# Second landing buffer for the block-transposed pairs of the attention tail, with the half-step schedule and end-of-projection order retimed around it

A Trainium2 kernel in raw Bass, reviewed for correctness before it was run.

## The reference

~~~python
import numpy as np
import jax
import jax.numpy as jnp
def _softmax(x, axis=-1):
    return jax.nn.softmax(x, axis=axis)
def _gelu(x):
    return jax.nn.gelu(x, approximate=True)
def _silu(x):
    return jax.nn.silu(x)
def _sigmoid(x):
    return jax.nn.sigmoid(x)
def _layernorm(x, axis=-1, eps=1e-05):
    m = jnp.mean(x, axis=axis, keepdims=True)
    v = jnp.var(x, axis=axis, keepdims=True)
    return (x - m) / jnp.sqrt(v + eps)
def _scatter_add(tgt, idx, src, axis=0):
    return tgt.at[idx].add(src)
def _segment_sum(src, seg, n):
    return jax.ops.segment_sum(src, seg, n)
kernel_name = 'mk_flamingo_gated_d1_seqx_r4_f0c29f'
def setup_inputs(seed: int=0):
    np.random.seed(seed)
    _w = jnp.asarray
    def _rec_inputs():
        import jax
        import jax.numpy as jnp
        _rk = jax.random.key(seed)
        x = 7.22e-05 + 1 * jax.random.normal(jax.random.fold_in(_rk, 1), (64, 128, 512), jnp.float32)
        _lenS = 128 - jax.random.randint(jax.random.fold_in(_rk, 7), (64,), 0, max(1, 128 // 4) + 1, jnp.int32)
        _lenS2 = 128 - jax.random.randint(jax.random.fold_in(_rk, 8), (64,), 0, max(1, 128 // 4) + 1, jnp.int32)
        _ctx_2048P = jax.random.normal(jax.random.fold_in(_rk, 11), (64, 16, 512), jnp.float32)
        _ctx_2048c = jax.random.dirichlet(jax.random.fold_in(_rk, 511), 0.3 * jnp.ones((16,), jnp.float32), (64, 128))
        _ctx_2048t = jnp.einsum('bsk,bkd->bsd', _ctx_2048c, _ctx_2048P)
        _ctx_2048t = _ctx_2048t * jax.lax.rsqrt(jnp.mean(jnp.square(_ctx_2048t)) + 1e-12) * 0.953939
        ctx_2048 = 4.13588e-05 + 0.999923 * (_ctx_2048t + 0.3 * jax.random.normal(jax.random.fold_in(_rk, 611), (64, 128, 512), jnp.float32))
        _g = jax.random.normal(jax.random.fold_in(_rk, 9001), (2, 1), jnp.float32)
        _g = jnp.sign(_g) * jnp.maximum(jnp.abs(_g), 1.0) + (_g == 0) * 1.0
        g_xattn = _g[0]
        g_ffn = _g[1]
        return (x, ctx_2048, g_xattn, g_ffn)
    x, ctx_2048, g_xattn, g_ffn = _rec_inputs()
    def _L0_xattn_setup():
        import jax, jax.numpy as jnp
        import numpy as np
        B, S, DIM, HD = (4, 256, 512, 128)
        H = DIM // HD
        GN_EPS = 0.001
        def _decay_masks(n_heads, seq_len):
            gam = 1.0 - 2.0 ** (-5.0 - jnp.arange(n_heads, dtype=jnp.float32))
            idx = jnp.arange(seq_len, dtype=jnp.float32)
            expo = idx[None, :] - idx[:, None]
            D = jnp.where(expo[None, :, :] <= 0, gam[:, None, None] ** expo[None, :, :], 0.0)
            return D / jnp.sqrt(D.sum(axis=-1))[:, None, :]
        key = jax.random.key(seed)
        ks = jax.random.split(key, 8)
        x = jax.random.normal(ks[0], (B, S, DIM), dtype=jnp.float32)
        k = jax.random.normal(ks[1], (B, S, DIM), dtype=jnp.float32)
        v = jax.random.normal(ks[2], (B, S, DIM), dtype=jnp.float32)
        Wh = jax.random.normal(ks[3], (H, HD, HD), dtype=jnp.float32) / np.sqrt(HD)
        wg_w = jax.random.normal(ks[4], (DIM, DIM), dtype=jnp.float32) / np.sqrt(DIM)
        wo_w = jax.random.normal(ks[5], (DIM, DIM), dtype=jnp.float32) / np.sqrt(DIM)
        gn_gamma = jnp.ones((DIM,), dtype=jnp.float32)
        gn_beta = jnp.zeros((DIM,), dtype=jnp.float32)
        return {'x': x, 'k': k, 'v': v, 'Wh': Wh, 'wg_w': wg_w, 'wo_w': wo_w, 'gn_gamma': gn_gamma, 'gn_beta': gn_beta}
    _L0_xattn_all = _L0_xattn_setup()
    _L0_xattn_in = {k: v for k, v in _L0_xattn_all.items() if k in ('Wh', 'wg_w', 'wo_w', 'gn_gamma', 'gn_beta')}
    del _L0_xattn_all
    def _L0_ffn_setup():
        import jax, jax.numpy as jnp
        import numpy as np
        HIDDEN = 512
        INTER = 1408
        B, S = (2, 512)
        def _ternary(key, shape):
            return jax.random.randint(key, shape, -1, 2).astype(jnp.float32)
        key = jax.random.key(seed)
        ks = jax.random.split(key, 7)
        x = jax.random.normal(ks[0], (B, S, HIDDEN), dtype=jnp.float32)
        gate_w = _ternary(ks[1], (INTER, HIDDEN))
        up_w = _ternary(ks[2], (INTER, HIDDEN))
        down_w = _ternary(ks[3], (HIDDEN, INTER))
        gate_s = jax.random.uniform(ks[4], (INTER,), minval=0.01, maxval=0.1, dtype=jnp.float32)
        up_s = jax.random.uniform(ks[5], (INTER,), minval=0.01, maxval=0.1, dtype=jnp.float32)
        down_s = jax.random.uniform(ks[6], (HIDDEN,), minval=0.01, maxval=0.1, dtype=jnp.float32)
        return {'x': x, 'gate_w': gate_w, 'up_w': up_w, 'down_w': down_w, 'gate_s': gate_s, 'up_s': up_s, 'down_s': down_s}
    _L0_ffn_all = _L0_ffn_setup()
    _L0_ffn_in = {k: v for k, v in _L0_ffn_all.items() if k in ('gate_w', 'up_w', 'down_w', 'gate_s', 'up_s', 'down_s')}
    del _L0_ffn_all
    return {'x': x, 'ctx_2048': ctx_2048, 'g_xattn': g_xattn, 'g_ffn': g_ffn, 'L0_xattn_Wh': _L0_xattn_in['Wh'], 'L0_xattn_wg_w': _L0_xattn_in['wg_w'], 'L0_xattn_wo_w': _L0_xattn_in['wo_w'], 'L0_xattn_gn_gamma': _L0_xattn_in['gn_gamma'], 'L0_xattn_gn_beta': _L0_xattn_in['gn_beta'], 'L0_ffn_gate_w': _L0_ffn_in['gate_w'], 'L0_ffn_up_w': _L0_ffn_in['up_w'], 'L0_ffn_down_w': _L0_ffn_in['down_w'], 'L0_ffn_gate_s': _L0_ffn_in['gate_s'], 'L0_ffn_up_s': _L0_ffn_in['up_s'], 'L0_ffn_down_s': _L0_ffn_in['down_s']}
def reference(x, ctx_2048, g_xattn, g_ffn, L0_xattn_Wh, L0_xattn_wg_w, L0_xattn_wo_w, L0_xattn_gn_gamma, L0_xattn_gn_beta, L0_ffn_gate_w, L0_ffn_up_w, L0_ffn_down_w, L0_ffn_gate_s, L0_ffn_up_s, L0_ffn_down_s):
    import jax
    import jax.numpy as jnp
    def _L0_xattn_ref(x, k, v, Wh, wg_w, wo_w, gn_gamma, gn_beta):
        import jax, jax.numpy as jnp
        import numpy as np
        B, S, DIM, HD = (4, 256, 512, 128)
        H = DIM // HD
        GN_EPS = 0.001
        def _decay_masks(n_heads, seq_len):
            gam = 1.0 - 2.0 ** (-5.0 - jnp.arange(n_heads, dtype=jnp.float32))
            idx = jnp.arange(seq_len, dtype=jnp.float32)
            expo = idx[None, :] - idx[:, None]
            D = jnp.where(expo[None, :, :] <= 0, gam[:, None, None] ** expo[None, :, :], 0.0)
            return D / jnp.sqrt(D.sum(axis=-1))[:, None, :]
        b, s, dim = x.shape
        h, hd, _ = Wh.shape
        xh = x.reshape(b, s, h, hd)
        kh = k.reshape(b, s, h, hd)
        vh = v.reshape(b, s, h, hd)
        Q = jnp.einsum('bshd,hde->bshe', xh, Wh)
        K = jnp.einsum('bshd,hde->bshe', kh, Wh)
        V = jnp.einsum('bshd,hde->bshe', vh, Wh)
        scores = jnp.einsum('bshe,bthe->bhst', Q, K) / jnp.sqrt(jnp.float32(hd))
        Dn = _decay_masks(h, s)
        masked = scores * Dn[None, :, :, :]
        A = jnp.maximum(jnp.abs(masked.sum(axis=0)), 1.0)
        O = jnp.einsum('hst,bthe->bshe', A, V).reshape(b, s, dim)
        mu = O.mean(axis=-1, keepdims=True)
        var = O.var(axis=-1, keepdims=True)
        Y = (O - mu) / jnp.sqrt(var + GN_EPS) * gn_gamma + gn_beta
        W = jax.nn.relu(x @ wg_w)
        return W * Y @ wo_w
    def _L0_ffn_ref(x, gate_w, up_w, down_w, gate_s, up_s, down_s):
        import jax, jax.numpy as jnp
        import numpy as np
        HIDDEN = 512
        INTER = 1408
        B, S = (2, 512)
        def _ternary(key, shape):
            return jax.random.randint(key, shape, -1, 2).astype(jnp.float32)
        b, s, h = x.shape
        xf = x.reshape(b * s, h)
        g = jnp.einsum('th,ih->ti', xf, gate_w) * gate_s
        u = jnp.einsum('th,ih->ti', xf, up_w) * up_s
        hdn = jax.nn.silu(g) * u
        out = jnp.einsum('ti,hi->th', hdn, down_w) * down_s
        return out.reshape(b, s, -1)
    x = x + jnp.tanh(g_xattn[0]) * _L0_xattn_ref(_layernorm(x, axis=-1), ctx_2048, ctx_2048, L0_xattn_Wh, L0_xattn_wg_w, L0_xattn_wo_w, L0_xattn_gn_gamma, L0_xattn_gn_beta)
    x = x + jnp.tanh(g_ffn[0]) * _L0_ffn_ref(_layernorm(x, axis=-1), L0_ffn_gate_w, L0_ffn_up_w, L0_ffn_down_w, L0_ffn_gate_s, L0_ffn_up_s, L0_ffn_down_s)
    return x
_drawn_inputs = setup_inputs
def setup_inputs(seed=0):
    import zlib
    import numpy as np
    out = dict(_drawn_inputs(seed))
    spreads = {'L0_xattn_gn_gamma': (1.0, 0.2), 'L0_xattn_gn_beta': (0.0, 0.1)}
    factors = {}
    for name, (base, spread) in spreads.items():
        noise = np.random.default_rng([zlib.crc32(name.encode()), seed]).standard_normal(out[name].shape)
        drawn = base * np.exp(spread * noise) if base else spread * noise
        out[name] = jnp.asarray(drawn.astype(out[name].dtype))
    for name, factor in factors.items():
        out[name] = (out[name] * factor).astype(out[name].dtype)
    return out
~~~

## The kernel before

This version passed the check below.

Parts that the change does not touch are left out, as marked.

~~~python
import numpy as np
import concourse.bass as bass
from concourse import mybir
from contextlib import ExitStack
B, S, D, H, HD, NI = 64, 128, 512, 4, 128, 11
INTER = NI * 128
NG = B // 4
LATE = B - 6
NS = 6
NP = (NG - NS) // 2
UP = 256.0
SEMAPHORES = (
    ["xt0", "xt1", "xt2", "whr", "whr2", "wgr0", "wgr1", "wgr2", "wgr3", "cols", "rows", "dec", "wor", "dld", "outb", "lowld", "vld"]
    + [f"xl{i}" for i in range(4)]
    + [f"{name}{i}" for name in ("ct", "vst", "wst", "wl", "xa", "x1s", "res", "out") for i in range(2)]
    + ["wys", "wyl", "x2s", "x2l"]
    + ["sres", "wld0", "wld1"]
    + ["ones", "eps", "rs", "rs2", "cthi", "ctlo", "sadd", "p15"]
    + ["wq0", "wq1", "wq2", "sst", "gst"]
    + ["p1", "p2", "p3", "p4", "p5", "p6", "p7", "p1c", "p5c", "sa", "sb", "oph", "hsh"]
    + ["sand", "opt", "opl", "oplp", "hsl", "u2", "c12", "c21", "c22", "ha", "hb"]
    + ["G", "tbx", "tbw", "tb2", "z", "v", "w", "lows", "o", "wo", "gm", "um", "dn"]
# ... lines 23 to 32 left out
            self.seen[name] = value
            self.engine.wait_ge(self.s[name], value)
RSTDS = 4 + B // 2 - 2
def xm(u, i):
    return 4 * u - 4 + i + 1
def xsplit(u, i):
    return 2 * u - 4 + i + 1
def ctl(g, h):
    return 4 * g + h - 1
HALVES = dict(o=0, stats=0, rstd=0, v_hi=1, normal=2, v_lo=2, blocks=3, v_load=3, y_out=4, y_in=7, w_load=8, affine=10, mul=11,
              x_again=11, hi=12, lo=12, wo=14, x1=14, rstd2=14, norm2=16, blocks2=17, x2_out=18)
SECOND = dict(blocks=0, y_out=1, y_in=4, w_load=4, affine=8, mul=9, x_again=9, hi=10, lo=10, wo=14, x1=14, rstd2=14, norm2=16,
              blocks2=17, x2_out=18)
def half_of(q, event):
    if q == 2:
        return SECOND.get(event, -1)
    if q == 3:
        return 3 + HALVES[event] + (2 if HALVES[event] >= 6 else 0)
    return 5 * (q - 4) + 10 + HALVES[event]
def pairs_at(event, half):
    return [q for q in range(2, B // 2) if half_of(q, event) == half]
def residues(of, j=0):
    return {"gate": 8, "down": 14, "sums": 15 + j}[of]
PARTS = [(0, 0, 5), (1, 0, 5), (0, 5, 9), (1, 5, 9), (0, 9, NI), (1, 9, NI)] + [(i, *part) for i in range(2, 8) for part in ((0, 5), (5, NI))]
def parts_with(m, i, unit):
    n = [k for k, (tile, first, end) in enumerate(PARTS) if tile == i and first <= unit < end][0]
    return len(PARTS) * m + n + 1
def slot_free(p, n):
# ... lines 61 to 65 left out
def gated_layer(nc, x, x_t, ctx_t, wh, wh_t, wg, wo, gate_t, up_t, down_t, cols, rows, decay, eye, out):
    f32, f32r, u32, i32 = mybir.dt.float32, mybir.dt.float32r, mybir.dt.uint32, mybir.dt.int32
    f16, bf16, u16 = mybir.dt.float16, mybir.dt.bfloat16, mybir.dt.uint16
    ALU = mybir.AluOpType
    ACT = mybir.ActivationFunctionType
    AX = mybir.AxisListType
    stack = ExitStack()
    with stack:
        def sb(name, shape, dt=f32):
            return stack.enter_context(nc.sbuf_tensor(name, shape, dt))
# ... lines 76 to 82 left out
        def placed(name, shape, dt=f32):
            at[name] = -(-nc.sbuf_base // 32) * 32
            return sb(name, shape, dt)
        def over(name, base, kib, shape, dt=f32):
            return nc.alloc_sbuf_tensor_at(name, shape, dt, offset=at[base] + int(1024 * kib))
        gate = placed("gate", [128, 4, INTER])
# ... lines 89 to 111 left out
        whs = part(32, 128, q=2, h=4)
        zt = part(36, 512, q=2, h=4)
        ct = [[part(52 + 16 * b + 8 * i, 512, h=4) for i in range(2)] for b in range(2)]
        def wh_and_z(q, h, b):
            at = 8192 + 512 * q + 128 * h
            apart = 1024 + 1536 * q + 384 * h + 128 * b
            return reg[:, at:at + 2 * apart].rearrange("p (a n) -> p a n", a=2)[:, :, 0:128]
        hid = [[over(f"hid{i}{m}", "reg", (m if m < 4 else m + 4 if m < 8 else m + 8, 20 + m)[i], [128, 512], f16)[:, :] for m in range(NI)]
               for i in range(2)]
        down_first = over("down_first", "reg", 33, [128, NI, 512], bf16)
        vs_later = [part(52 + 4 * i, 512, b=2) for i in range(2)]
        x2t = [over(f"x2t{i}", "reg", 68 + 8 * i, [128, 4, 512], f16) for i in range(2)]
        wos = [[over(f"wos{i}{k}", "reg", 4 + 8 * i + k, [128, 512], f16)[:, :] for k in range(4)] for i in range(2)]
        vs_first = [part(36 + 4 * i, 512, b=2) for i in range(2)]
        wyt_first = [over(f"wyt_first{i}", "reg", 32 + 2 * i, [128, 4, 128], f16) for i in range(2)]
        xr = placed("xr", [128, 8, 512])
        xn = placed("xn", [128, 2, 512])
        tmp = sb("tmp", [128, 4, 512])
        raw = placed("raw", [128, 4, 512])
# ... lines 131 to 177 left out
        ps = [stack.enter_context(nc.psum_tensor(f"ps{i}", [128, 4, 2, 128], f32)) for i in range(2)]
        banks = [p[:, 2 * i:2 * i + 2, :, :].rearrange("p a b n -> p (a b n)") for p in ps for i in range(2)]
        po = stack.enter_context(nc.psum_tensor("po", [128, 2, 2, 256], f32))
        ptb = stack.enter_context(nc.psum_tensor("ptb", [128, 4, 128], f32))
        pyb = stack.enter_context(nc.psum_tensor("pyb", [128, 512], f32))
        pz = [po[:, i, :, :].rearrange("p a n -> p (a n)") for i in range(2)]
        v_s = nc.dram_tensor("v_scratch", [128, B, D], f32, kind="Internal").ap()
        w_s = nc.dram_tensor("w_scratch", [NG, 128, 4, 512], f32, kind="Internal").ap()
        wy_s = nc.dram_tensor("wy_scratch", [2, 2, 128, D], f32, kind="Internal").ap()
        x2_s = nc.dram_tensor("x2_scratch", [B // 2, 2, 128, D], f32, kind="Internal").ap()
        ws_s = nc.dram_tensor("ws_scratch", [NI, 128, 2, 7, 128], f32, kind="Internal").ap()
        top_s = nc.dram_tensor("top_scratch", [128, 6], f32, kind="Internal").ap()
        x1_s = nc.dram_tensor("x1_scratch", [128, B, D], f32, kind="Internal").ap()
# ... lines 191 to 236 left out
        def wyt_of(t):
            if t in (1, 3):
                return wyt_first
            return [w[:, :, 128 * (t % 2):128 * (t % 2) + 128] for w in wyt]
        def wt_of(q):
            return xbuf[:, :, :].rearrange("p t (k n) -> p (t k) n", n=256) if q == 1 else raw[:, 2:4, :].rearrange("p t (k n) -> p (t k) n", n=256)
        def tile_of(pair, t):
            return pair[:, :, 128 * (t % 2):128 * (t % 2) + 128]
        def wo_from(k):
            return up[:, 1 + 2 * (k // 2), 512 * (k % 2):512 * (k % 2) + 512]
        def x2_pair(q, i):
            return x2t[i][:, :, 256 * (q % 2):256 * (q % 2) + 256]
        s = {name: stack.enter_context(nc.semaphore(f"s_{name}")) for name in SEMAPHORES}
        block = stack.enter_context(nc.Block())
        @block.sync
        def _(e):
            p = Program(e, s)
            def x_load(q):
                p.wait_ge(*(("mv", 2 * q - 2) if q >= 4 else ("xn", 2 * q - 2)))
                e.dma_start(xr[:, 2 * q % 4:2 * q % 4 + 2, :], x_v[:, 2 * q:2 * q + 2, :]).then_inc(s[f"xl{q % 4}"], 16)
# ... lines 257 to 279 left out
            def low_load(c, half):
# ... lines 281 to 283 left out
                e.dma_start(stg[:, :], down_flat[:, at:at + 704]).then_inc(s["lowld"], 16)
            def v_load(q):
                if q:
                    p.wait_ge("vlo", q)
                else:
                    p.wait_ge("ctlo", ctl(NG - 1, 1))
                p.wait_ge("vst0", 16 * (q + 1))
                p.wait_ge("vst1", 16 * (q + 1))
                e.dma_start(raw[:, 0:2, :], v_s[:, 2 * q:2 * q + 2, :]).then_inc(s["vld"], 16)
            def w_load(q):
                if q == 0:
                    p.wait_ge("ctlo", ctl(NG - 1, 3))
                elif q == 1:
                    p.wait_ge("sst", 64)
# ... lines 298 to 330 left out
            def out_store(q):
                p.wait_ge("of", 2 * q + 2)
                e.dma_start(out_v[:, 2 * q:2 * q + 2, :], xr[:, 4 + 2 * (q % 2):6 + 2 * (q % 2), :]).then_inc(s[f"out{q % 2}"], 16)
            def y_out(q):
                p.wait_ge("wyb", 2 * q - 2)
                if q > 3:
                    p.wait_ge("wyl", 64 * (q - 3))
                e.dma_start(wy_s[q % 2].rearrange("t p n -> p t n"), tbuf).then_inc(s["wys"], 16)
            def x2_out(q):
                p.wait_ge("x2b", 2 * q - 2)
                e.dma_start(x2_s[q].rearrange("t p n -> p t n"), xbuf[:, :, :]).then_inc(s["x2s"], 16)
            def sums_store(u):
                k, half = divmod(u, 2)
# ... lines 344 to 368 left out
            def pair_in(q):
                p.wait_ge("x2s", 16 * (q - 1))
                if q < 2 * NS + 4:
                    p.wait_ge("wo", B)
                else:
                    p.wait_ge("opl", 5 * ((q - 2 * NS) // 4))
                to = fb if q % 4 < 2 else fa
                blocks_in(x2_s[q], to[:, q % 2, :, :], "x2l")
            def blocks_in(scratch, dst, name):
                src = scratch.rearrange("t (u r) (c a j) -> a r c (t u) j", u=4, c=4, a=4)
                for a in range(4):
                    to = dst[32 * a:32 * a + 32, :, :].rearrange("r c (x j) -> r c x j", j=32)
                    e.dma_start(to, src[a]).then_inc(s[name], 16)
            def y_in(q):
                p.wait_ge("wys", 16 * (q - 1))
                p.wait_ge(*(("wm", q + 2) if q > 2 else ("wm", 4)))
                blocks_in(wy_s[q % 2], turned[0], "wyl")
            def x2_in(q):
                p.wait_ge("x2s", 16 * (q - 1))
                if q > 2:
                    p.wait_ge("tb2e", q + 2)
                blocks_in(x2_s[q], turned[1], "x2l")
            e.dma_start(xr[:, 0, :], x_v[:, 0, :]).then_inc(s["xt0"], 16)
            e.dma_start(xr[:, 1, :], x_v[:, 1, :]).then_inc(s["xl0"], 16)
            e.dma_start(ident[:, :], eye).then_inc(s["xt2"], 16)
            e.dma_start(xr[:, 2, :], x_v[:, 2, :]).then_inc(s["xt1"], 16)
            e.dma_start(xr[:, 3, :], x_v[:, 3, :]).then_inc(s["xl1"], 16)
            e.dma_start(wh_first[0], wh_t.rearrange("h e d -> e h d")).then_inc(s["whr"], 16)
            for k in range(4):
                e.dma_start(tmp[:, k, :], wg[128 * k:128 * k + 128, :]).then_inc(s[f"wgr{k}"], 16)
            ct_load(0, 1)
# ... lines 400 to 472 left out
            for g in range(NS):
                for step in range(15):
# ... lines 475 to 477 left out
                    if step == 4:
                        residual(2 * g)
                        residual(2 * g + 1)
                    if n >= 14 and n <= 74 and (n - 14) % 12 == 0:
                        c = (n - 14) // 12
                        weights_copy((G1, G2, U2)[c // 2], c % 2)
                    for half in (2 * n, 2 * n + 1):
                        for q in pairs_at("x2_out", half):
                            x2_out(q)
                            x1_store(q)
                        for q in pairs_at("y_out", half):
                            y_out(q)
                        for q in pairs_at("v_load", half):
                            if 2 < q < B // 2 - 2:
                                v_load(q + 2)
                        for q in pairs_at("y_in", half):
                            y_in(q)
                        for q in pairs_at("w_load", half):
                            w_load(q)
                        for q in pairs_at("x_again", half):
                            x_again(q)
                    if g == 0 and step == 1:
                        x1_store(0)
                        x1_store(1)
                    if g + 1 < NS and step == (9 if g else 10):
                        x2_in(2 * g + 2)
                    if g + 1 < NS and step == (12 if g else 13):
                        x2_in(2 * g + 3)
                    if g == NS - 1:
                        if step == 5:
                            for q in range(4):
                                pair_in(2 * NS + q)
                        if step in (8, 9, 10):
                            weights_in(step - 8)
                    if step == 13:
                        out_store(2 * g)
            out_store(2 * NS - 1)
            for m in range(NP):
                q = 2 * NS + 4 * m
# ... lines 517 to 542 left out
        def _(e):
            p = Program(e, s)
            def xt_hi(t):
                p.wait_ge("tbx", t + 1)
                e.copy(xt_to(t, 0), bank_x(t)).then_inc(s["tbxh"])
            def x_hi(u, half):
                p.wait_ge("xn", xm(u, 2 + half))
                if half == 0 and u % 2 == 0:
                    p.wait_ge("w", 2 * u - 4)
                e.copy(unit_to(u, 0, half), unit(u, half)).then_inc(s["tbxh"])
            def ct_hi(g, h):
                p.wait_ge(f"ct{h // 2}", 16 * (g + 1))
                if g >= 2:
                    p.wait_ge("v", 4 * g - 4)
                e.copy(ct[g % 2][0][:, h, :], raw[:, h, :]).then_inc(s["cthf"])
            def z_hi(n):
                p.wait_ge("z", n + 1)
                e.copy(zt[:, 0, n % 4, :], pz[n % 2]).then_inc(s["zhi"])
            def ct_first(h):
                p.wait_ge(f"ct{h // 2}", 16)
                e.copy(ct[0][0][:, h, :], raw[:, h, :]).then_inc(s["cthf"])
            def wh_square():
                p.wait_ge("whr", 16)
# ... lines 566 to 573 left out
            def v_out(t):
# ... lines 575 to 577 left out
                else:
                    p.wait_ge("scaledlo", 4 + t)
                e.copy(tmp[:, 2 + t % 2, :].rearrange("p (h n) -> p h n", h=4), ps[t % 2][:, :, 0, :]).then_inc(s["vev"])
            def w_out(t):
                p.wait_ge("w", t + 1)
# ... lines 583 to 590 left out
            def w_store(t):
                p.wait_ge("wev", t + 1)
                e.dma_start(w_s[t // 4, :, t % 4, :], tmp[:, t % 2, :]).then_inc(s[f"wst{t % 2}"], 16)
            def v_hi(q):
                p.wait_ge("vld", 16 * (q + 1))
                if q == 0:
# ... lines 597 to 599 left out
                else:
                    p.wait_ge("o", q - 1 if q < 4 else q)
                e.copy(vs_of(q)[0], raw[:, 0:2, :]).then_inc(s["vhi"])
            def wo_sum(k):
                p.wait_ge("wor", 64)
# ... lines 605 to 608 left out
            def y_normal(t):
# ... lines 610 to 616 left out
                e.activation(nbuf[:, t % 2, :].rearrange("p (a n) -> p a n", a=2), po[:, :, t % 2, :], ACT.Identity,
                             bias=nm[:, t % 8:t % 8 + 1], scale=rs[:, t % 8:t % 8 + 1]).then_inc(s["nr"])
            def affine(dst, src):
                for k in range(4):
                    last = e.activation(dst[:, k, :], src[:, k, :], ACT.Identity, bias=gb[:, 1, k:k + 1], scale=gb[:, 0, k:k + 1])
                last.then_inc(s["aff"])
            def y_affine(t):
                p.wait_ge("inv", 5)
                p.wait_ge("tbw", t + 1)
                if t >= 2:
                    p.wait_ge("wm", t - 1)
                affine(tile_of(turned[0], t), bank_y(t))
            def y_pair_affine(q):
                p.wait_ge("wyl", 64 * (q - 1))
                affine(turned[0], turned[0])
            def wy_hi(t):
                p.wait_ge("wm", t + 1)
                if t == 1:
                    p.wait_ge("v", B)
                elif t:
                    p.wait_ge("wo", t - 1)
                e.copy(wyt_of(t)[0][:, :, :], tile_of(wt_of(t // 2), t)).then_inc(s["tbwh"])
            def norm2_pair(q):
                for t in (2 * q, 2 * q + 1):
# ... lines 641 to 647 left out
            def x2_hi(t):
                p.wait_ge("tb2", t + 1)
                e.copy(x2_to(t, 0), bank_y(t)).then_inc(s["tb2h"])
            def wy_pair_hi(q):
                p.wait_ge("wm", q + 3)
                p.wait_ge("wo", 2 * q if q > 2 else 3)
                e.copy(wyt[0][:, :, :], wt_of(q)).then_inc(s["tbwh"])
            def x2_pair_hi(q):
                p.wait_ge("x2l", 64 * (q - 1))
                p.wait_ge("um", 11 * (q // 2))
                e.copy(x2_pair(q, 0), turned[1][:, :, :]).then_inc(s["tb2h"])
            def hidden_hi(m):
                p.wait_ge("h", m + 1)
                if m == 0:
                    p.wait_ge("w", B)
                e.copy(hid[0][m % 11], tmp[:, m % 3, :]).then_inc(s["hhi"])
            def operand_hi(m, k):
                o = (A1, B2, A2, T1, T2, T3, T4)[k]
                if k == 0 and m == 0:
                    p.wait_ge("um", NI * NS)
                elif k == 0:
                    p.wait_ge("p4", NI * m)
                if k == 0:
                    p.wait_ge("x2l", 64 * (2 * NS + 4 * m + 2))
                if k >= 3:
                    p.wait_ge("opt", 4 * m + {T1: 1, T3: 2, T2: 3, T4: 4}[o])
                e.copy(split(o, 0), before_split(o)).then_inc(s["oph"])
            def p1_copy(n):
                p.wait_ge("p1", n + 1)
                if n >= 2:
                    p.wait_ge("c21", n - 1)
                e.copy(p1b[n % 2][:, :], bank_p1[n % 2]).then_inc(s["p1c"])
            def p5_copy(n):
                p.wait_ge("p5", n + 1)
                if n >= 2:
                    p.wait_ge("c22", n - 1)
                e.copy(p5b[n % 2][:, :], bank_p5[n % 2]).then_inc(s["p5c"])
            def silu_a(n):
                p.wait_ge("p2", n + 1)
# ... lines 687 to 696 left out
            def split_hi(m, part):
# ... lines 698 to 702 left out
                else:
                    p.wait_ge("wo", B)
                    p.wait_ge("wylo", B // 2 - 2)
                    p.wait_ge("tb2e", 2 + 2 * NS)
                    p.wait_ge("x2s", 16 * (B // 2 - 2))
                e.copy(hsp[t % 2][0][:, i0:i1, :], hall[:, i0:i1, 128 * i:128 * i + 128]).then_inc(s["hsh"])
            def down_pack(i):
                if i == 0:
                    p.wait_ge("dld", 64)
                    p.wait_ge("o", 4)
                    p.wait_ge("wo", 4)
                e.copy(down_first[:, 3 * i:min(3 * i + 3, NI), :], down[:, 3 * i:min(3 * i + 3, NI), :].bitcast(bf16)[:, :, 1::2]).then_inc(s["dpk"])
            def silu(g, j):
                m, n = 11 * g + j, 15 * g + j
# ... lines 717 to 770 left out
            for g in range(1, NG):
# ... lines 772 to 804 left out
                    w_out(4 * g)
                x_hi(2 * g + 3, 0)
                if g < NG - 2:
                    w_store(4 * g)
                x_hi(2 * g + 3, 1)
                v_out(4 * g + 2)
                w_out(4 * g + (1 if g < NG - 2 else 0))
                v_store(4 * g + 2)
                v_out(4 * g + 3)
                w_store(4 * g + (1 if g < NG - 2 else 0))
                v_store(4 * g + 3)
                if 3 <= g < 7:
                    wo_hi(g - 3)
                ct_hi(g + 1, 2)
                ct_hi(g + 1, 3)
                if g < NG - 2:
                    w_out(4 * g + 2)
                    w_store(4 * g + 2)
            w_out(LATE)
            p.wait_ge("cols", 16)
            e.activation(tg[:, :], colsb[:, 2 * NI:2 * NI + 2], ACT.Tanh).then_inc(s["tg"])
            w_out(LATE + 1)
            v_hi(1)
            y_affine(0)
# ... lines 829 to 858 left out
                for q in pairs_at("norm2", half):
                    norm2_pair(q)
            for g in range(NS):
                for step in range(15):
                    n = 15 * g + step
                    if 1 <= step <= 11:
                        hidden_hi(11 * g + step - 1)
                    if g + 1 < NS and step == 11:
                        x2_pair_hi(2 * g + 2)
                    if g + 1 < NS and step == 14:
                        x2_pair_hi(2 * g + 3)
                    attention(2 * n)
                    if step < 11:
                        silu(g, step)
                    if g == 0 and 7 <= step < 11:
                        down_pack(step - 7)
                    attention(2 * n + 1)
                    if g == NS - 1 and step >= 11:
                        for k in ((0, 1, 2), (3,), (4, 5), (6,))[step - 11]:
# ... lines 878 to 898 left out
        def _(e):
            p = Program(e, s)
            def stats(t):
                if t in (0, 2):
                    p.wait_ge("xt1" if t else "xt0", 16)
# ... lines 904 to 910 left out
            def norm(t):
# ... lines 912 to 915 left out
                e.tensor_scalar(xn[:, t % 2, :], xr[:, t % 4, :], mv[:, t % 8, 0:1], rs[:, t % 8:t % 8 + 1],
                                ALU.subtract, ALU.mult).then_inc(s["xn"])
            def xt_lo(t):
                p.wait_ge("tbxh", t + 1)
                e.tensor_tensor(xt_to(t, 1), bank_x(t), xt_to(t, 0), ALU.subtract).then_inc(s["tbxe"])
            def normal(u, steps=(0, 1)):
                p.wait_ge("tbx", u + 3)
                p.wait_ge(f"xt{(u - 2) % 3}", 16 * ((u - 2) // 3 + 2))
# ... lines 924 to 1015 left out
            def low_sums(u, quarter):
                p.wait_ge("sadd", 4 * u + 4)
                n = (768, 640)[u % 2]
                low_bits(sums[u % 2][:, :, :, :].rearrange("p j o n -> p (j o n)")[:, n * quarter:n * quarter + n], "sand")
            def v_lo(q):
                p.wait_ge("vhi", q + 1)
                e.tensor_tensor(vs_of(q)[1], raw[:, 0:2, :], f(vs_of(q)[0]), ALU.subtract).then_inc(s["vlo"])
            def wo_limit(k):
                p.wait_ge("wohi", 2 * k + 1)
# ... lines 1025 to 1028 left out
            def wo_lo(k):
                p.wait_ge("wohi", 2 * k + 2)
                e.scalar_tensor_tensor(wos[1][k], wo_from(k), wo_lim[:, 1, k:k + 1], wos[0][k], ALU.mult, ALU.subtract).then_inc(s["wolo"])
            def wg_top(k):
                e.tensor_reduce(wg_max[:, k:k + 1], wgs[0][:, k, :], AX.X, ALU.max, apply_absolute_value=True).then_inc(s["lim"])
# ... lines 1034 to 1038 left out
            def y_normal(t):
# ... lines 1040 to 1043 left out
                e.tensor_scalar(nbuf[:, t % 2, :].rearrange("p (a n) -> p a n", a=2), po[:, :, t % 2, :],
                                mv[:, t % 8, 0:1], rs[:, t % 8:t % 8 + 1], ALU.subtract, ALU.mult).then_inc(s["nr"])
            yb_read = [("vst1", 16 * (B // 2))]
            def y_blocks(t):
# ... lines 1048 to 1052 left out
                e.transpose(tbuf[:, t % 2, :], nbuf[:, t % 2, :]).then_inc(s["wyb"])
            def wy_mul(t):
                p.wait_ge("aff", t + 1)
                p.wait_ge(f"wl{t // 2 % 2}", 16)
                wt = tile_of(wt_of(t // 2), t)
                e.tensor_tensor(wt, wt, tile_of(turned[0], t), ALU.mult).then_inc(s["wm"])
            def wy_pair_mul(q):
                p.wait_ge("aff", q + 3)
                p.wait_ge(f"wl{q % 2}", 16 * (q // 2 + 1))
                e.tensor_tensor(wt_of(q), wt_of(q), turned[0][:, :, :], ALU.mult).then_inc(s["wm"])
            def wy_lo(t):
                p.wait_ge("tbwh", t + 1)
                e.tensor_tensor(wyt_of(t)[1][:, :, :], tile_of(wt_of(t // 2), t), wyt_of(t)[0][:, :, :],
                                ALU.subtract).then_inc(s["tbwe"])
            def x1(t):
                p.wait_ge("wo", t + 1)
                p.wait_ge(f"xa{t // 2 % 2}", 16 * (t // 4 + 1))
                p.wait_ge("inv", 6)
                e.scalar_tensor_tensor(xr[:, t % 4, :], py(t), tgx[:, 0:1], xr[:, t % 4, :], ALU.mult, ALU.add).then_inc(s["x1"])
            def stats2(t):
                p.wait_ge("x1", t + 1)
                e.bn_stats(st2[:, t % 4, :], xr[:, t % 4, :]).then_inc(s["st2"])
                p.wait_ge("st2", t + 1)
                e.bn_aggr(mv2[:, t % 8, :], st2[:, t % 4, :]).then_inc(s["mv2"])
            def norm2(t):
                p.wait_ge("rs2", t + 1)
                p.wait_ge("mv2", t + 1)
                p.wait_ge("x1", t + 1)
                if t >= 2:
                    p.wait_ge("tb2", t - 1)
                e.tensor_scalar(xn[:, t % 2, :], xr[:, t % 4, :], mv2[:, t % 8, 0:1], rs2[:, t % 8:t % 8 + 1],
                                ALU.subtract, ALU.mult).then_inc(s["xn2"])
            def x2_lo(t):
                p.wait_ge("tb2h", t + 1)
                e.tensor_tensor(x2_to(t, 1), bank_y(t), x2_to(t, 0), ALU.subtract).then_inc(s["tb2e"])
            def x2_blocks(t):
                p.wait_ge("xn2", t + 1)
                if t >= 6:
                    p.wait_ge("x2s", 16 * (t // 2 - 2))
                e.transpose(xbuf[:, t % 2, :], xn[:, t % 2, :]).then_inc(s["x2b"])
            def x2_pair_lo(q):
                p.wait_ge("tb2h", q + 3)
                e.tensor_tensor(x2_pair(q, 1), turned[1][:, :, :], x2_pair(q, 0), ALU.subtract).then_inc(s["tb2e"])
            def combine(m, k):
                a1, a2, b1, b2 = fa[:, :, 0:2, :], fa[:, :, 2:4, :], fb[:, :, 0:2, :], fb[:, :, 2:4, :]
                dst, x, y = ((a1, b1, a1), (b1, b2, b1), (b2, b2, a1), (a2, a2, b2))[k]
                p.wait_ge("opl", 5 * m + 1)
                if k >= 2:
                    p.wait_ge("oplp", 2 * m + k - 1)
                p.wait_ge("opt", 4 * m + k)
                p.wait_ge("x2l", 64 * (2 * NS + 4 * m + 2))
                e.tensor_tensor(dst, x, y, ALU.subtract).then_inc(s["opt"])
            def operand_lo(m, k):
                o = (A1, B2, A2, T1, T2, T3, T4)[k]
                p.wait_ge("oph", 7 * m + k + 1)
                e.tensor_tensor(split(o, 1), before_split(o), split(o, 0), ALU.subtract).then_inc(s["oplp" if k in (1, 2) else "opl"])
            def prepare_beside(m, i):
                if i == 0:
# ... lines 1111 to 1217 left out
            e.scalar_tensor_tensor(gs_[1][:, :, :].rearrange("p h n -> p (h n)"), banks[0], lim[:, 1:2],
                                   gs_[0][:, :, :].rearrange("p h n -> p (h n)"), ALU.mult, ALU.subtract).then_inc(s["scaledlo"])
            wg_lo(0)
            wg_lo(1)
# ... lines 1222 to 1228 left out
            e.tensor_tensor(whs[:, 1, :, :], wh_first[1], f(whs[:, 0, :, :]),
                            ALU.subtract).then_inc(s["whlo"])
            stats(6)
            z_lo(2)
# ... lines 1233 to 1242 left out
            for g in range(1, NG):
                n, more = 4 * g + 4, g + 1 < NG
                z_lo(4 * g)
                z_lo(4 * g + 1)
                if more:
                    normal(2 * g + 2, (0,))
                z_lo(4 * g + 2)
                z_lo(4 * g + 3)
                if more:
                    normal(2 * g + 2, (1,))
                if g == 1:
                    stats(10)
                    stats(11)
                if more and g - 1 in (7, 8, 9, 10, 12, 13, 14):
                    low_sums(*((0, 1), (0, 3), (1, 1), (1, 3), (2, 1), (2, 3), (3, 2))[(7, 8, 9, 10, 12, 13, 14).index(g - 1)])
                if n + 4 < B:
                    stats(n + 4)
                v_acc(4 * g)
                if not more:
                    low_sums(3, 2)
# ... lines 1263 to 1283 left out
                if n + 6 < B:
                    stats(n + 6)
                if g in (7, 8, 9, 10, 12, 13, 14):
                    low_sums(*((0, 0), (0, 2), (1, 0), (1, 2), (2, 0), (2, 2), (3, 0))[(7, 8, 9, 10, 12, 13, 14).index(g)])
                if g == 14:
                    low_sums(3, 1)
                v_acc(4 * g + 3)
                if n + 7 < B:
                    stats(n + 7)
                if 2 <= g < 14:
                    low_weights(g - 2, 1)
                if 4 <= g < 8:
                    wo_lo(g - 4)
                if g in (8, 9):
                    wg_top(2 * g - 15)
            p.wait_ge("acc", B)
            p.wait_ge("dec", 16)
            p.wait_ge("xlo", xsplit(B // 2 - 1, 1))
            e.scalar_tensor_tensor(xr[:, 7, :].rearrange("p (h n) -> p h n", h=4), acc, lim[:, 0:1],
# ... lines 1303 to 1308 left out
            e.scalar_tensor_tensor(a_sb[1][:, :], xr[:, 7, :], 1.0, f(a_sb[0][:, :]), ALU.max,
                                   ALU.subtract).then_inc(s["alo"])
            p.wait_ge("and", 24)
            p.wait_ge("sand", 16)
# ... lines 1313 to 1361 left out
            for g in range(NS):
                for step in range(15):
                    if 1 <= step <= 11:
                        hidden(g, step - 1)
                    if step == 0 and g:
                        finish(4 * g - 1)
                    if step >= 12:
                        finish(4 * g + step - 12)
                    if g + 1 < NS and step == 11:
                        x2_pair_lo(2 * g + 2)
                    if g + 1 < NS and step == 14:
                        x2_pair_lo(2 * g + 3)
                    if g == NS - 1 and step >= 11:
                        prepare(0, step - 11)
                    if g == NS - 1 and step >= 12:
                        down_move(2 * step - 24)
                        down_move(2 * step - 23)
                    for half in (30 * g + 2 * step, 30 * g + 2 * step + 1):
                        for q in pairs_at("blocks2", half):
                            x2_blocks(2 * q)
# ... lines 1382 to 1422 left out
        def _(e):
# ... lines 1424 to 1534 left out
            def hidden_lo(m):
                p.wait_ge("hhi", m + 1)
                e.tensor_tensor(hid[1][m % 11], tmp[:, m % 3, :], hid[0][m % 11], ALU.subtract).then_inc(s["hlo"])
            e.memset(ones[:, :], 1.0).then_inc(s["ones"])
            e.memset(nhalf[:, :], -0.5).then_inc(s["ones"])
# ... lines 1540 to 1582 left out
                    rstd_pair(2 * g + 5)
                if added:
                    weight_sums(2 * g - (9 if g < 9 else 11))
                if g == 9:
                    weights_residue(0)
                    weights_residue(1)
                if g in (10, 11):
                    weights_residue(g - 8)
            weights_residue(6)
            y_rstd(0)
            y_rstd(1)
            y_rstd(2)
            y_rstd(3)
            weights_residue(7)
            rstd2(0)
            rstd2(1)
            rstd2(2)
            rstd2(3)
            y_rstd_pair(2)
            def attention(half):
                for q in pairs_at("rstd", half):
                    y_rstd_pair(q)
                for q in pairs_at("lo", half):
# ... lines 1606 to 1639 left out
        def _(e):
# ... lines 1641 to 1953 left out
            for g in range(1, NG):
# ... lines 1955 to 1970 left out
                if not more:
                    w(LATE - 1, (3,))
                    v(4 * g + 2, 0)
                    v(4 * g + 2, 1)
                    v(4 * g + 3, 0)
                    v(4 * g + 3, 1)
                    break
                if g > 1:
                    rows(2 * g + 3)
                if g < NG - 2:
                    w(4 * g)
                if g == 1:
                    rows(5)
                v(4 * g + 2, 0)
                v(4 * g + 2, 1)
                w(4 * g + (1 if g < NG - 2 else 0))
                v(4 * g + 3, 0)
                v(4 * g + 3, 1)
                if g < NG - 2:
                    w(4 * g + 2)
                else:
                    w(LATE - 1, (0, 1))
            w(LATE)
            w(LATE + 1)
            w(LATE + 2, (0,))
            o(0)
            p.wait_ge("lowm", 1)
            p.wait_ge("ones", 1)
            p.wait_ge("xn", xm(B // 2 - 1, 3))
            e.matmul(ptb[0:1, 0, 0:1], lowm[:, :], ones[:, :], start=True, stop=True).then_inc(s["lows"])
            w(LATE + 2, (1, 2, 3))
            y_t(0)
            w(LATE + 3, (0, 1))
            o(1)
            w(LATE + 3, (2,))
            y_t(1)
            w(LATE + 3, (3,))
            wo_mm(0, (0, 1))
            w(LATE + 4, (0,))
            y_t(2)
# ... lines 2011 to 2045 left out
def kernel(x, ctx_2048, g_xattn, g_ffn, L0_xattn_Wh, L0_xattn_wg_w, L0_xattn_wo_w, L0_xattn_gn_gamma, L0_xattn_gn_beta,
# ... lines 2047 to 2077 left out
    args = [nc.dram_tensor(n, a.shape, _mybir.dt.from_np(a.dtype), kind="ExternalInput").ap() for n, a in arrays.items()]
    args.append(nc.dram_tensor("out", (B, S, D), _mybir.dt.float32, kind="ExternalOutput").ap())
# ... lines 2080 to 2083 left out
~~~

## The change

The block-transposed y and x2 pairs used to land in one buffer each, so every reload had to wait until the previous pair was consumed. The change adds `turned_odd` in the dead `ct` space, alternates buffers by pair parity, and relaxes the reload waits by one pair. The `HALVES` and `SECOND` tables and the `x2_in` steps are then retimed to use the slack, and `x1_store` gets its own event. At the end of the projection phase some `w` matmuls, `ct_hi`, `low_weights` and `weights_residue` calls are moved so that engines idle less.

~~~diff
--- before.py
+++ after.py
@@ -38,18 +38,18 @@
 def xsplit(u, i):
     return 2 * u - 4 + i + 1
 def ctl(g, h):
     return 4 * g + h - 1
-HALVES = dict(o=0, stats=0, rstd=0, v_hi=1, normal=2, v_lo=2, blocks=3, v_load=3, y_out=4, y_in=7, w_load=8, affine=10, mul=11,
-              x_again=11, hi=12, lo=12, wo=14, x1=14, rstd2=14, norm2=16, blocks2=17, x2_out=18)
-SECOND = dict(blocks=0, y_out=1, y_in=4, w_load=4, affine=8, mul=9, x_again=9, hi=10, lo=10, wo=14, x1=14, rstd2=14, norm2=16,
-              blocks2=17, x2_out=18)
+HALVES = dict(o=0, stats=0, rstd=0, v_hi=1, normal=2, v_lo=2, blocks=3, v_load=3, y_out=4, y_in=6, w_load=7, affine=9, mul=10,
+              x_again=11, hi=11, lo=11, wo=14, x1=14, rstd2=14, x1_out=16, norm2=17, blocks2=18, x2_out=19)
+SECOND = dict(blocks=0, y_out=1, y_in=3, w_load=4, affine=9, mul=11, x_again=9, hi=12, lo=12, wo=15, x1=15, rstd2=15, x1_out=17, norm2=17,
+              blocks2=18, x2_out=20)
 def half_of(q, event):
     if q == 2:
         return SECOND.get(event, -1)
     if q == 3:
-        return 3 + HALVES[event] + (2 if HALVES[event] >= 6 else 0)
-    return 5 * (q - 4) + 10 + HALVES[event]
+        return 3 + HALVES[event] + (3 if HALVES[event] >= 6 else 0)
+    return 5 * (q - 4) + 11 + HALVES[event]
 def pairs_at(event, half):
     return [q for q in range(2, B // 2) if half_of(q, event) == half]
 def residues(of, j=0):
     return {"gate": 8, "down": 14, "sums": 15 + j}[of]
@@ -117,8 +117,9 @@
             apart = 1024 + 1536 * q + 384 * h + 128 * b
             return reg[:, at:at + 2 * apart].rearrange("p (a n) -> p a n", a=2)[:, :, 0:128]
         hid = [[over(f"hid{i}{m}", "reg", (m if m < 4 else m + 4 if m < 8 else m + 8, 20 + m)[i], [128, 512], f16)[:, :] for m in range(NI)]
                for i in range(2)]
+        turned_odd = [over(f"turned_odd{i}", "reg", 72 + 8 * i, [128, 4, 256]) for i in range(2)]
         down_first = over("down_first", "reg", 33, [128, NI, 512], bf16)
         vs_later = [part(52 + 4 * i, 512, b=2) for i in range(2)]
         x2t = [over(f"x2t{i}", "reg", 68 + 8 * i, [128, 4, 512], f16) for i in range(2)]
         wos = [[over(f"wos{i}{k}", "reg", 4 + 8 * i + k, [128, 512], f16)[:, :] for k in range(4)] for i in range(2)]
@@ -243,8 +244,12 @@
         def tile_of(pair, t):
             return pair[:, :, 128 * (t % 2):128 * (t % 2) + 128]
         def wo_from(k):
             return up[:, 1 + 2 * (k // 2), 512 * (k % 2):512 * (k % 2) + 512]
+        def turned_y(q):
+            return turned[0] if q % 2 == 0 else turned_odd[0]
+        def turned_x2(q):
+            return turned[1] if q % 2 == 0 else turned_odd[1]
         def x2_pair(q, i):
             return x2t[i][:, :, 256 * (q % 2):256 * (q % 2) + 256]
         s = {name: stack.enter_context(nc.semaphore(f"s_{name}")) for name in SEMAPHORES}
         block = stack.enter_context(nc.Block())
@@ -380,15 +385,15 @@
                     to = dst[32 * a:32 * a + 32, :, :].rearrange("r c (x j) -> r c x j", j=32)
                     e.dma_start(to, src[a]).then_inc(s[name], 16)
             def y_in(q):
                 p.wait_ge("wys", 16 * (q - 1))
-                p.wait_ge(*(("wm", q + 2) if q > 2 else ("wm", 4)))
-                blocks_in(wy_s[q % 2], turned[0], "wyl")
+                p.wait_ge("wm", q + 1 if q > 3 else 4)
+                blocks_in(wy_s[q % 2], turned_y(q), "wyl")
             def x2_in(q):
                 p.wait_ge("x2s", 16 * (q - 1))
-                if q > 2:
-                    p.wait_ge("tb2e", q + 2)
-                blocks_in(x2_s[q], turned[1], "x2l")
+                if q > 3:
+                    p.wait_ge("tb2e", q + 1)
+                blocks_in(x2_s[q], turned_x2(q), "x2l")
             e.dma_start(xr[:, 0, :], x_v[:, 0, :]).then_inc(s["xt0"], 16)
             e.dma_start(xr[:, 1, :], x_v[:, 1, :]).then_inc(s["xl0"], 16)
             e.dma_start(ident[:, :], eye).then_inc(s["xt2"], 16)
             e.dma_start(xr[:, 2, :], x_v[:, 2, :]).then_inc(s["xt1"], 16)
@@ -483,8 +488,9 @@
                         weights_copy((G1, G2, U2)[c // 2], c % 2)
                     for half in (2 * n, 2 * n + 1):
                         for q in pairs_at("x2_out", half):
                             x2_out(q)
+                        for q in pairs_at("x1_out", half):
                             x1_store(q)
                         for q in pairs_at("y_out", half):
                             y_out(q)
                         for q in pairs_at("v_load", half):
@@ -498,14 +504,14 @@
                             x_again(q)
                     if g == 0 and step == 1:
                         x1_store(0)
                         x1_store(1)
-                    if g + 1 < NS and step == (9 if g else 10):
+                    if g + 1 < NS and step == (7 if g else 11):
                         x2_in(2 * g + 2)
-                    if g + 1 < NS and step == (12 if g else 13):
+                    if g + 1 < NS and step == (9 if g else 13):
                         x2_in(2 * g + 3)
                     if g == NS - 1:
-                        if step == 5:
+                        if step == 6:
                             for q in range(4):
                                 pair_in(2 * NS + q)
                         if step in (8, 9, 10):
                             weights_in(step - 8)
@@ -627,9 +633,9 @@
                     p.wait_ge("wm", t - 1)
                 affine(tile_of(turned[0], t), bank_y(t))
             def y_pair_affine(q):
                 p.wait_ge("wyl", 64 * (q - 1))
-                affine(turned[0], turned[0])
+                affine(turned_y(q), turned_y(q))
             def wy_hi(t):
                 p.wait_ge("wm", t + 1)
                 if t == 1:
                     p.wait_ge("v", B)
@@ -654,9 +660,9 @@
                 e.copy(wyt[0][:, :, :], wt_of(q)).then_inc(s["tbwh"])
             def x2_pair_hi(q):
                 p.wait_ge("x2l", 64 * (q - 1))
                 p.wait_ge("um", 11 * (q // 2))
-                e.copy(x2_pair(q, 0), turned[1][:, :, :]).then_inc(s["tb2h"])
+                e.copy(x2_pair(q, 0), turned_x2(q)[:, :, :]).then_inc(s["tb2h"])
             def hidden_hi(m):
                 p.wait_ge("h", m + 1)
                 if m == 0:
                     p.wait_ge("w", B)
@@ -810,14 +816,18 @@
                 v_out(4 * g + 2)
                 w_out(4 * g + (1 if g < NG - 2 else 0))
                 v_store(4 * g + 2)
                 v_out(4 * g + 3)
+                if g == NG - 2:
+                    ct_hi(g + 1, 2)
+                    ct_hi(g + 1, 3)
                 w_store(4 * g + (1 if g < NG - 2 else 0))
                 v_store(4 * g + 3)
                 if 3 <= g < 7:
                     wo_hi(g - 3)
-                ct_hi(g + 1, 2)
-                ct_hi(g + 1, 3)
+                if g < NG - 2:
+                    ct_hi(g + 1, 2)
+                    ct_hi(g + 1, 3)
                 if g < NG - 2:
                     w_out(4 * g + 2)
                     w_store(4 * g + 2)
             w_out(LATE)
@@ -864,9 +874,9 @@
                     if 1 <= step <= 11:
                         hidden_hi(11 * g + step - 1)
                     if g + 1 < NS and step == 11:
                         x2_pair_hi(2 * g + 2)
-                    if g + 1 < NS and step == 14:
+                    if g + 1 < NS and step == (13 if g else 14):
                         x2_pair_hi(2 * g + 3)
                     attention(2 * n)
                     if step < 11:
                         silu(g, step)
@@ -1058,9 +1068,9 @@
                 e.tensor_tensor(wt, wt, tile_of(turned[0], t), ALU.mult).then_inc(s["wm"])
             def wy_pair_mul(q):
                 p.wait_ge("aff", q + 3)
                 p.wait_ge(f"wl{q % 2}", 16 * (q // 2 + 1))
-                e.tensor_tensor(wt_of(q), wt_of(q), turned[0][:, :, :], ALU.mult).then_inc(s["wm"])
+                e.tensor_tensor(wt_of(q), wt_of(q), turned_y(q)[:, :, :], ALU.mult).then_inc(s["wm"])
             def wy_lo(t):
                 p.wait_ge("tbwh", t + 1)
                 e.tensor_tensor(wyt_of(t)[1][:, :, :], tile_of(wt_of(t // 2), t), wyt_of(t)[0][:, :, :],
                                 ALU.subtract).then_inc(s["tbwe"])
@@ -1091,9 +1101,9 @@
                     p.wait_ge("x2s", 16 * (t // 2 - 2))
                 e.transpose(xbuf[:, t % 2, :], xn[:, t % 2, :]).then_inc(s["x2b"])
             def x2_pair_lo(q):
                 p.wait_ge("tb2h", q + 3)
-                e.tensor_tensor(x2_pair(q, 1), turned[1][:, :, :], x2_pair(q, 0), ALU.subtract).then_inc(s["tb2e"])
+                e.tensor_tensor(x2_pair(q, 1), turned_x2(q)[:, :, :], x2_pair(q, 0), ALU.subtract).then_inc(s["tb2e"])
             def combine(m, k):
                 a1, a2, b1, b2 = fa[:, :, 0:2, :], fa[:, :, 2:4, :], fb[:, :, 0:2, :], fb[:, :, 2:4, :]
                 dst, x, y = ((a1, b1, a1), (b1, b2, b1), (b2, b2, a1), (a2, a2, b2))[k]
                 p.wait_ge("opl", 5 * m + 1)
@@ -1249,8 +1259,10 @@
                 z_lo(4 * g + 2)
                 z_lo(4 * g + 3)
                 if more:
                     normal(2 * g + 2, (1,))
+                if g == 14:
+                    low_weights(11, 1)
                 if g == 1:
                     stats(10)
                     stats(11)
                 if more and g - 1 in (7, 8, 9, 10, 12, 13, 14):
@@ -1289,9 +1301,9 @@
                     low_sums(3, 1)
                 v_acc(4 * g + 3)
                 if n + 7 < B:
                     stats(n + 7)
-                if 2 <= g < 14:
+                if 2 <= g < 13:
                     low_weights(g - 2, 1)
                 if 4 <= g < 8:
                     wo_lo(g - 4)
                 if g in (8, 9):
@@ -1368,9 +1380,9 @@
                     if step >= 12:
                         finish(4 * g + step - 12)
                     if g + 1 < NS and step == 11:
                         x2_pair_lo(2 * g + 2)
-                    if g + 1 < NS and step == 14:
+                    if g + 1 < NS and step == (13 if g else 14):
                         x2_pair_lo(2 * g + 3)
                     if g == NS - 1 and step >= 11:
                         prepare(0, step - 11)
                     if g == NS - 1 and step >= 12:
@@ -1588,13 +1600,13 @@
                     weights_residue(1)
                 if g in (10, 11):
                     weights_residue(g - 8)
             weights_residue(6)
+            weights_residue(7)
             y_rstd(0)
             y_rstd(1)
             y_rstd(2)
             y_rstd(3)
-            weights_residue(7)
             rstd2(0)
             rstd2(1)
             rstd2(2)
             rstd2(3)
@@ -1976,30 +1988,32 @@
                     v(4 * g + 3, 1)
                     break
                 if g > 1:
                     rows(2 * g + 3)
-                if g < NG - 2:
-                    w(4 * g)
+                w(4 * g, range(4) if g < NG - 2 else (0,))
                 if g == 1:
                     rows(5)
                 v(4 * g + 2, 0)
                 v(4 * g + 2, 1)
-                w(4 * g + (1 if g < NG - 2 else 0))
+                if g < NG - 2:
+                    w(4 * g + 1)
+                else:
+                    w(4 * g, (1, 2, 3))
                 v(4 * g + 3, 0)
                 v(4 * g + 3, 1)
                 if g < NG - 2:
                     w(4 * g + 2)
                 else:
                     w(LATE - 1, (0, 1))
             w(LATE)
-            w(LATE + 1)
-            w(LATE + 2, (0,))
+            w(LATE + 1, (0, 1))
             o(0)
             p.wait_ge("lowm", 1)
             p.wait_ge("ones", 1)
             p.wait_ge("xn", xm(B // 2 - 1, 3))
             e.matmul(ptb[0:1, 0, 0:1], lowm[:, :], ones[:, :], start=True, stop=True).then_inc(s["lows"])
-            w(LATE + 2, (1, 2, 3))
+            w(LATE + 1, (2, 3))
+            w(LATE + 2)
             y_t(0)
             w(LATE + 3, (0, 1))
             o(1)
             w(LATE + 3, (2,))
~~~

## The check

The check is the build for the chip, then a run in the instruction-level simulator with its race detector on. The run must end, and the outputs must be finite and agree with the reference within bounds. The ways it can end:

A. it passes
B. a data race: two accesses to the same memory (SBUF, PSUM or DRAM) that nothing orders, a PSUM bank conflict among them
C. a semaphore race: a wait that different increments can meet, or an increment or clear that is not ordered with a wait and can change what the wait sees
D. deadlock or hang: instructions wait on each other for ever, whether the build finds the cycle, the simulator stops, or the run times out
E. NaN or inf turns up in an output or on the way
F. wrong values: finite, but they differ from the reference by more than the check allows
G. a read of memory that was never written or still holds another tile's data, or an access out of bounds
H. the build refuses the kernel: no space, an operand or instruction that the hardware rules do not allow, or a check of the builder such as low-precision accumulation
I. the chip stops the program with an error

## The review, before the run

**Placement of `turned_odd`.** The two tiles take 4 KiB each, at 72..76 and 80..84 KiB of `reg`. `x2t` holds 68..72 and 76..80, `vs_later` 52..60, and `hid` ends at 31. The old owner is `ct[1]` (68..84). Its last readers are the `v` matmuls, which precede `y_t` on TensorE, so `wm` 4 (for `y_in(3)`) and `x2s` 32 (for `x2_in(3)`) cover it. Safe as far as the shown lines go.

**Buffer reuse.** `wm` is q+3 after pair q, so `wm` q+1 means `mul(q-2)` is done. `tb2e` q+1 means `x2_pair_lo(q-2)` is done. Both are right for two slots.

**Semaphores `wyl` and `x2l`.** Two reloads may now be in flight on one counter.
- Before the change, `y_in(q)` waited for `mul(q-1)`, so the affine wait on pair q-1 was already past.
- Now `y_in(3)` waits only on `wys` 32 and `wm` 4. Nothing shown orders it after `y_pair_affine(2)`, which waits on `wyl` 64.
- From g = 1, `x2_in(2g+2)` and `x2_in(2g+3)` go out at steps 7 and 9, before `x2_pair_hi(2g+2)` at step 11.
- The Trainium skill's "DMA: Bandwidth & Descriptors" asks for one semaphore per in-flight slot, because a later transfer's early increments can fill the count. The kernel otherwise splits such semaphores by parity (`wl`, `xa`, `x1s`). This may be a weakness. Whether it is reported depends on how the detector orders DMAs of one queue.

**Order of the queues at g = 0, step 11 (least trust).** Sync runs both halves of a step and only then `x2_in`. Step 11 covers halves 22 and 23.
- `half_of(5, "w_load")` = 5 + 11 + 7 = 23, so `w_load(5)` is issued before `x2_in(2)`, which moved from step 10 to step 11.
- `wt_of(q)` is `raw[:, 2:4]` for every q except 1. `w_load(5)` therefore overwrites pair 4's W and must wait for `lo(4)`. The wait itself is in omitted lines, but the version before had the same reuse and passed.
- `lo(4)` needs `hi(4)`, which is `wy_pair_hi(4)` on ScalarE. `half_of(4, "hi")` = 11 + 11 = 22.
- At step 11 ScalarE calls `x2_pair_hi(2 * g + 2)` before `attention(2 * n)`, so `x2_pair_hi(2)` stands ahead of `wy_pair_hi(4)`.
- `x2_pair_hi(2)` waits for `x2l` 64, and only `x2_in(2)` supplies that.

The loop closes: `w_load(5)` → `lo(4)` → `hi(4)` behind `x2_pair_hi(2)` → `x2_in(2)` behind `w_load(5)`. In the old tables `w_load(5)` was also at half 23, but `x2_in(2)` followed half 21, so it was issued first. A second `turned` buffer does not break this cycle.

**Other steps.**
- `x2_in(3)` follows half 27 and `w_load(6)` is at 28, so there is no such loop.
- Later groups issue `x2_in` at steps 7 and 9, ahead of the consumers at 11 and 13.
- `pair_in` at step 6 of the last group follows `wo` of pair 31 at half 160. `x2_out(31)` at half 165 is still inside the 180 halves.
- `x1_out` precedes `x_again(q+2)`: halves b+16 and b+21.

**End of phase one.**
- `w(56)` split around `v(58)` uses other banks than `v`, which goes to `ps`.
- `w(59)` now stays open across the `lows` matmul into `ptb`. This is fine if `w` accumulates outside `ptb`. The bank is not shown, though `w(60)` was open there before.
- `low_weights(11, 1)` runs once, later on the same engine.
- `ct_hi(15, 2)` and `ct_hi(15, 3)` move ahead of two stores. No shown wait ties them to those stores.

**Numerics and shapes.** Operands and dtypes are unchanged; `[128, 4, 256]` matches `turned`.

The deadlock follows from program order. The one doubt is whether the shared counter is reported earlier, since `y_in(3)` precedes step 11.

A 0.05, B 0.04, C 0.32, D 0.54, E 0.005, F 0.02, G 0.015, H 0.005, I 0.005

Forecast: D

## The result

The version deadlocked.

~~~text
DeadlockException: Deadlock detected!
simulate(): machine quiescent with 19 timeline(s) still parked — deadlock:
  core 0 I-12850: parked on SemWait { wait: SyncWait { sync_type: semaphore, id: 195, ant_name: Some("s_tbwh"), wait_mode: sem_ge_imm, wait_value: Some(7), wait_reg: None }, receive_overhead_ns: 12 }
  core 0 I-2735: parked on SemWait { wait: SyncWait { sync_type: semaphore, id: 140, ant_name: Some("s_x2l"), wait_mode: sem_ge_imm, wait_value: Some(64), wait_reg: None }, receive_overhead_ns: 4 }
  core 0 I-511: parked on SemWait { wait: SyncWait { sync_type: semaphore, id: 232, ant_name: Some("s_wylo"), wait_mode: sem_ge_imm, wait_value: Some(3), wait_reg: None }, receive_overhead_ns: 0 }
  core 0 I-5702: parked on SemWait { wait: SyncWait { sync_type: semaphore, id: 196, ant_name: Some("s_tb2h"), wait_mode: sem_ge_imm, wait_value: Some(5), wait_reg: None }, receive_overhead_ns: 7 }
  core 0 I-5704: parked on DeviceAcquire { device: Engine { engine: DVE, component: WAIT_STAGE }, role: OTHER, parts: DeviceParts { mask: 65535, mode: 0 } }
  core 0 I-5707: parked on DeviceAcquire { device: Engine { engine: DVE, component: WAIT_STAGE }, role: OTHER, parts: DeviceParts { mask: 65535, mode: 0 } }
  core 0 I-9036: parked on SemWait { wait: SyncWait { sync_type: semaphore, id: 195, ant_name: Some("s_tbwh"), wait_mode: sem_ge_imm, wait_value: Some(7), wait_reg: None }, receive_overhead_ns: 35 }
  core 0 I-9038: parked on DeviceAcquire { device: Engine { engine: Pool, component: WAIT_STAGE }, role: OTHER, parts: DeviceParts { mask: 65535, mode: 0 } }
  core 0 I-9040: parked on DeviceAcquire { device: Engine { engine: Pool, component: WAIT_STAGE }, role: OTHER, parts: DeviceParts { mask: 65535, mode: 0 } }
  core 0 I-9042: parked on DeviceAcquire { device: Engine { engine: Pool, component: WAIT_STAGE }, role: OTHER, parts: DeviceParts { mask: 65535, mode: 0 } }
  core 0 I-9044: parked on DeviceAcquire { device: Engine { engine: Pool, component: WAIT_STAGE }, role: OTHER, parts: DeviceParts { mask: 65535, mode: 0 } }
  core 0 I-9046: parked on DeviceAcquire { device: Engine { engine: Pool, component: WAIT_STAGE }, role: OTHER, parts: DeviceParts { mask: 65535, mode: 0 } }
  core 0 I-9048: parked on DeviceAcquire { device: Engine { engine: Pool, component: WAIT_STAGE }, role: OTHER, parts: DeviceParts { mask: 65535, mode: 0 } }
  core 0 I-9050: parked on DeviceAcquire { device: Engine { engine: Pool, component: WAIT_STAGE }, role: OTHER, parts: DeviceParts { mask: 65535, mode: 0 } }
[cut]
~~~

## The repair

A later version passed the same check. Against the failing version:

~~~diff
--- before.py
+++ after.py
@@ -499,19 +499,19 @@
                         for q in pairs_at("y_in", half):
                             y_in(q)
                         for q in pairs_at("w_load", half):
                             w_load(q)
                         for q in pairs_at("x_again", half):
                             x_again(q)
                     if g == 0 and step == 1:
                         x1_store(0)
                         x1_store(1)
-                    if g + 1 < NS and step == (7 if g else 11):
+                    if g + 1 < NS and step == (7 if g else 10):
                         x2_in(2 * g + 2)
                     if g + 1 < NS and step == (9 if g else 13):
                         x2_in(2 * g + 3)
                     if g == NS - 1:
                         if step == 6:
                             for q in range(4):
                                 pair_in(2 * NS + q)
                         if step in (8, 9, 10):
                             weights_in(step - 8)
~~~

## Why

**The lines.** The change moved the first reload of x2 one step later in the sync program: `if g + 1 < NS and step == (7 if g else 11):`, where the old line had 10 for `g == 0`. The consumer on ScalarE stayed where it was: `if g + 1 < NS and step == 11:` calls `x2_pair_hi(2 * g + 2)` and only then `attention(2 * n)`.

**Order in each queue, g = 0, step 11.** Here n = 11, so the halves are 22 and 23.
- Sync handles both halves first and reaches the `x2_in` test afterwards. `half_of(5, "w_load")` = 5 + 11 + 7 = 23, so `w_load(5)` stands ahead of `x2_in(2)`.
- ScalarE has `x2_pair_hi(2)` first. `half_of(4, "hi")` = 11 + 11 = 22, so `wy_pair_hi(4)` comes behind it in `attention(22)`.

**The cycle, matched to the message.**
- `s_wylo` at 3 is the sync wait. The total `B // 2 - 2` = 30 shows one increment for each of pairs 2 to 31, so 3 means `lo(4)`. The body of `w_load` for this case is left out. That this wait belongs to `w_load(5)` rests on `wt_of` sharing `raw[:, 2:4]`, on the half number and on the fit with the other waits.
- `s_tbwh` at 7 is `wy_pair_hi(4)`: four `wy_hi` calls, then pairs 2, 3 and 4. I-9036 waits for it, followed by Pool instructions stuck behind, which fits `lo(4)`. I-12850 waits for the same value. TensorE's `wo` for that pair is the likely owner, by elimination.
- `s_x2l` at 64 is `x2_pair_hi(2)`: 64 * (2 - 1). Only `x2_in(2)` supplies the first 64.
- `s_tb2h` at 5 is `x2_pair_lo(2)` on VectorE, with `p.wait_ge("tb2h", q + 3)`. It is a bystander behind ScalarE.

So `w_load(5)` waits for `lo(4)`. That waits for `wy_pair_hi(4)`, which stands behind `x2_pair_hi(2)`. That in turn waits for `x2_in(2)`, which stands behind `w_load(5)`. The one buffer reuse in the cycle is that of `raw[:, 2:4]`, not of `turned`, so the second `turned` buffer could not break it.

**The repair.** The one changed line restores `10`. `x2_in(2)` now follows half 21 and precedes `w_load(5)` at half 23. Its own wait, `x2s` at 16, comes from `x2_out(2)`, which the new `SECOND` table puts at half 20, earlier in the same step 10. For q = 2 there is no `tb2e` wait. This removes the edge that closed the cycle, so it is a cure.

In the version before the change, `w_load(5)` was also at half 23 (5 + 10 + 8) and `hi(4)` at half 22 (10 + 12), with `x2_in(2)` at step 10. The retimed tables did not move that pair of events.

**What has no part in it.** The repair leaves `turned_odd`, the relaxed `wm` and `tb2e` waits, the split of `x1_out` from `x2_out`, the moved `ct_hi`, `low_weights`, `weights_residue` and `w` calls, and the steps 7, 9 and 13 of the later groups. The later version passed with all of them.

**Not settled.** The dump is cut, with five of the 19 parked timelines not printed. The passing run also shows only that the check does not object to two reloads counting on one of `wyl` and `x2l`. It does not show how the counters behave on a chip.

## On a chip

Yes: the engines would wait on each other for ever and the run would end in a timeout. The waits are explicit in the code, and the Trainium skill's "DMA: Bandwidth & Descriptors" says that a semaphore wait for a DMA happens on the issuing sequencer before dispatch, so `x2_in(2)` could not get past `w_load(5)`. This was not run on a chip.

## The review in hindsight

The review forecast D and named the exact cycle. The deciding step was to place the two queues side by side at g = 0, step 11: "Sync runs both halves of a step and only then `x2_in`", set against `x2_pair_hi(2 * g + 2)` standing before `attention(2 * n)`. It computed halves 23 and 22 and checked that the old order, after half 21, had no such loop. The dump's waits on `s_x2l` 64, `s_tbwh` 7 and `s_wylo` 3 are the links it listed.

It also saw that the `w_load` wait was in omitted lines and supported it by buffer reuse through `wt_of`, which the message bears out.

The chance of 0.32 on C came from two reloads sharing `wyl` or `x2l`. The repaired version keeps that sharing and passed, so the check does not object to it. The review had left that question open.

## What to carry to other kernels

When a call in a hand-scheduled program moves by one step, list for that step what every engine's queue holds ahead of it and behind it, and follow the waits until they end or close a loop. A DMA that produces data must be issued before any call in its own queue whose wait depends, through other engines, on the consumer of that data. A second buffer relaxes reuse waits but does not change program order within a queue.
